# A change to a kernel

A Trainium2 kernel in raw Bass for eight cores. Each change is traced through the code before it is run; then its result is given, and at the end why.

## The inputs

From the reference program:

~~~python
kernel_name = 'mk_rec_standalone_d1_rec_r8_054f4d'
~~~

The reference program's inputs, by name, type and shape, before any split over the cores:

~~~text
r_sequence_ids: int32 [1024, 200]
r_retrieved_indices: int32 [1024, 50]
L0_rec_item_embeddings: float32 [12500, 512]
L0_rec_W_rec: float32 [512, 512]
L0_rec_b_rec: float32 [512]
L0_rec_gate_W: float32 [512, 1024]
L0_rec_gate_b: float32 [512]
L0_rec_proj_W: float32 [12500, 512]
L0_rec_proj_b: float32 [12500]
~~~

## The kernel

This version passes the check below.

~~~python
from contextlib import ExitStack
import concourse.bass as bass
from concourse import mybir
ACT = mybir.ActivationFunctionType
ALU = mybir.AluOpType
F32 = mybir.dt.float32
F32R = mybir.dt.float32r
BF16 = mybir.dt.bfloat16
I32 = mybir.dt.int32
U16 = mybir.dt.uint16
U8 = mybir.dt.uint8
FP8 = mybir.dt.float8e5
P = 128
CORES = 8
BATCH, SEQ, TOPK, ITEMS, HID = 1024, 200, 50, 12500, 512
ROWS = BATCH // CORES
KT = HID // P
HI = -(-(ITEMS + 1) // P)
TILE_HIST, TILE_RETR = SEQ // 2, TOPK // 2
TILE_IDS = TILE_HIST + TILE_RETR
LO_WORDS, HI_WORDS = P // 2, HI // 2
RETR_WEIGHT = 256
FP8_ONE, FP8_RETR_WEIGHT = 0x3C, 0x5C
NO_ITEM = 63 << 8
SIDE, DUP = 4, 4
GROUP_ROWS = 4 * [24] + [16, 8, 4, 4]
GROUP_FIRST = [sum(GROUP_ROWS[:g]) for g in range(len(GROUP_ROWS))]
GROUPS, G = len(GROUP_ROWS), max(GROUP_ROWS)
ONEHOTS = 4
ACT_GROUPS = 4
TABLE_ROWS = 8
TABLE_SPANS = [(g, r, min(r + TABLE_ROWS, GROUP_FIRST[g] + GROUP_ROWS[g]))
               for g in range(GROUPS) for r in range(GROUP_FIRST[g], GROUP_FIRST[g] + GROUP_ROWS[g], TABLE_ROWS)]
TABLES = len(TABLE_SPANS)
TABLE_SLOTS = 3
WARM_UP, BETWEEN, KEEP_BUSY = 31, {0: 4, 1: 4, 2: 4}, 5
NCOL = 512
NBLK = -(-ITEMS // NCOL)
LAST_COLS = ITEMS - (NBLK - 1) * NCOL
BIAS_P, BIAS_N = 125, 100
QUARTERS = 4
QUARTER = P // QUARTERS
BIAS_COLS = NBLK // QUARTERS * NCOL + LAST_COLS
E_UNITS = HI // 2
W_UNITS = NBLK * KT // 2
UNITS = E_UNITS + W_UNITS
RAW, EXTRA, PARTS = 16, 8, 4
TAIL = 2
COUNT_AT = 2
BIAS_STORE, BIAS_LOAD = 20, 36
GATE_AFTER = RAW - 1
EARLY_SPLITS, SPLIT_AT = 1, 1
STAGE = 3
STORES = [sum(i % STAGE == s for i in list(range(NBLK // 2)) + [NBLK // 2 - 1, NBLK // 2]) for s in range(STAGE)]
assert NBLK % QUARTERS == 1 and ROWS == P and TILE_IDS <= P and HI % 2 == 0 and BIAS_P * BIAS_N == ITEMS and TAIL < PARTS
assert SEQ < RETR_WEIGHT and TOPK < RETR_WEIGHT
assert 4 * EXTRA * 2 * HID <= 2 * G * ONEHOTS * 2 * (LO_WORDS + HI_WORDS)
EARLY = (2 * 2 * G * ONEHOTS * (LO_WORDS + HI_WORDS) + 2 * (LO_WORDS + SIDE * HI_WORDS + P + DUP * 2 * ROWS)
         + (2 * 4 + 5 * 2) * 2 * ROWS + 2 * HI * ROWS)
SPARE = EARLY - 4 * (EXTRA * 2 * HID + STAGE * 2 * NCOL + 2 * HID + 5 * KT * ROWS) - 2 * BIAS_COLS
def group_tables(g):
    return [i for i in range(TABLES) if TABLE_SPANS[i][0] == g]
def block_cols(n):
    return NCOL if n < NBLK - 1 else LAST_COLS
def raw_slot(u):
    if u < E_UNITS:
        return u % RAW
    w = (u - E_UNITS) % (RAW + EXTRA)
    return RAW + w if w < EXTRA else (E_UNITS + w - EXTRA) % RAW
def raw_before(u):
    return next((v for v in range(u - 1, -1, -1) if raw_slot(v) == raw_slot(u)), None)
def raw_loads(u):
    return sum(raw_slot(v) == raw_slot(u) for v in range(u + 1))
def load_order():
    order, w = [], E_UNITS
    for u in range(E_UNITS):
        order.append(u)
        if u == GATE_AFTER:
            order.append("gate")
        if u >= RAW + 4 and u % 4 == 0 and w < E_UNITS + EXTRA:
            order.append(w)
            w += 1
    return order + list(range(w, UNITS))
def build(nc, ids, emb, w_rec, b_rec, w_gate, b_gate, w_proj, b_proj, out):
    bias_dram = nc.dram_tensor("bias_dram", (3, ITEMS), BF16, kind="Internal").ap()
    with ExitStack() as ctx:
        def sb(name, shape, dt, stack=ctx):
            return stack.enter_context(nc.sbuf_tensor(name, shape, dt))
        def sem(name):
            return ctx.enter_context(nc.semaphore(name))
        raw = sb("raw", [P, RAW, 2 * HID], F32)
        high = sb("high", [P, PARTS, 2 * HID], F32R)
        low = sb("low", [P, PARTS, 2 * HID], F32R)
        weight = sb("weight", [P, PARTS, 2, 2, ROWS], F32R)
        ident = sb("ident", [P, P], F32)
        ones = sb("ones", [P, P], BF16)
        brec_sb = sb("brec_sb", [P, KT], F32)
        bgate_sb = sb("bgate_sb", [P, KT], F32)
        bias_sb = sb("bias_sb", [P, BIAS_N], F32)
        bias_part = sb("bias_part", [P, 3, BIAS_N], BF16)
        row_i = sb("row_i", [P, 1], I32)
        is_hist = sb("is_hist", [P, 1], F32)
        is_retr = sb("is_retr", [P, 1], F32)
        wrap = sb("wrap", [P, 1], F32)
        bad_hist = sb("bad_hist", [P, 1], F32)
        word_factor = sb("word_factor", [P, 1], F32)
        word_shift = sb("word_shift", [P, 1], F32)
        length = sb("length", [P, 1], F32)
        recip = sb("recip", [P, 1], F32)
        sigmoid_out = sb("sigmoid_out", [P, 1], F32)
        with ExitStack() as early:
            lo_word = sb("lo_word", [P, ONEHOTS, 2 * G, LO_WORDS], U16, early)
            hi_word = sb("hi_word", [P, ONEHOTS, 2 * G // SIDE, HI_WORDS, SIDE], U16, early)
            lo_ramp = sb("lo_ramp", [P, LO_WORDS], U16, early)
            hi_ramp = sb("hi_ramp", [P, HI_WORDS, SIDE], U16, early)
            column = sb("column", [P, P], U16, early)
            lo_runs = sb("lo_runs", [P, 2 * ROWS, DUP], U16, early)
            raw_ids = sb("raw_ids", [P, 2 * ROWS], I32, early)
            from_end = sb("from_end", [P, 2 * ROWS], F32, early)
            no_item = sb("no_item", [P, 2 * ROWS], BF16, early)
            mask = sb("mask", [P, 2, ROWS], BF16, early)
            item = sb("item", [P, 2 * ROWS], U16, early)
            lo_id = sb("lo_id", [P, 2 * ROWS], U16, early)
            hi_id = sb("hi_id", [P, 2 * ROWS], U16, early)
            counts = sb("counts", [P, HI, ROWS], U16, early)
        with ExitStack() as later:
            raw_extra = sb("raw_extra", [P, EXTRA, 2 * HID], F32, later)
            bias_row = sb("bias_row", [P, BIAS_COLS], BF16, later)
            stage = sb("stage", [P, STAGE, 2 * NCOL], F32, later)
            pooled = sb("pooled", [P, HID], F32, later)
            retr = sb("retr", [P, HID], F32, later)
            pooled_t = sb("pooled_t", [P, KT, ROWS], F32, later)
            retr_t = sb("retr_t", [P, KT, ROWS], F32, later)
            user = sb("user", [P, KT, ROWS], F32, later)
            gate = sb("gate", [P, KT, ROWS], F32, later)
            mix = sb("mix", [P, KT, ROWS], F32, later)
            sb("spare", [P, SPARE // 4], F32, later)
            wgate_sb = sb("wgate_sb", [P, 2 * KT, HID], F32, later)
            wrec_sb = sb("wrec_sb", [P, KT, HID], F32, later)
        mix_high, mix_low = (weight[:, slot, :, :, :].rearrange("p t w b -> p (t w) b") for slot in (0, 1))
        psum = ctx.enter_context(nc.psum_tensor("psum", [P, 8, 512], F32))
        hist_sum, retr_sum = psum[:, 0, :], psum[:, 1, :]
        table = psum[:, 2:8, :].rearrange("p (s c) (d n) -> p s (c d) n", s=TABLE_SLOTS, d=TABLE_ROWS // 2)
        valid_count = psum[:, 2, 0:1]
        pooled_turn = psum[:, 2:4, 0:2 * P].rearrange("p h (k b) -> p h k b", k=2)
        retr_turn = psum[:, 4, :].rearrange("p (k b) -> p k b", k=KT)
        user_sum = [psum[:, bank, 0:ROWS] for bank in (5, 6, 7, 0)]
        gate_sum = [psum[:, bank, 0:ROWS] for bank in (1, 2, 3, 4)]
        logits = [psum[:, bank, 0:NCOL] for bank in (5, 6, 7, 0, 1, 2, 3, 4)]
        def raw_of(u):
            s = raw_slot(u)
            return raw[:, s, :] if s < RAW else raw_extra[:, s - RAW, :]
        def width(u):
            return 2 * HID if u < E_UNITS else 2 * block_cols((u - E_UNITS) // 2)
        def cols_of(g):
            return slice(2 * GROUP_FIRST[g], 2 * (GROUP_FIRST[g] + GROUP_ROWS[g]))
        def sets_of(g):
            return 2 * GROUP_ROWS[g] // SIDE
        lo_bytes = lo_word.rearrange("p s c w -> p (s c w)").bitcast(FP8)\
            .rearrange("p (s c v) -> p s c v", s=ONEHOTS, v=P)
        hi_bytes = hi_word.rearrange("p s h j r -> p (s h j r)").bitcast(FP8)\
            .rearrange("p (s h j r c) -> p s h j r c", s=ONEHOTS, h=2 * G // SIDE, r=SIDE, c=2)
        count_bytes = counts.bitcast(U8).rearrange("p h (b c) -> p h c b", c=2)
        ids_loaded = sem("ids_loaded")
        small_loaded = sem("small_loaded")
        raw_loaded = [sem(f"raw_loaded{s}") for s in range(RAW + EXTRA)]
        weights_loaded = sem("weights_loaded")
        bias_stored = sem("bias_stored")
        bias_loaded = sem("bias_loaded")
        stored = [sem(f"stored{s}") for s in range(STAGE)]
        ramps_ready = sem("ramps_ready")
        dve_step = sem("dve_step")
        mask_ready = sem("mask_ready")
        lo_split = sem("lo_split")
        lo_spread = sem("lo_spread")
        hi_compared = sem("hi_compared")
        lo_compared = sem("lo_compared")
        late_hi_ready = sem("late_hi_ready")
        hi_ready = sem("hi_ready")
        lo_ready = sem("lo_ready")
        table_ready = sem("table_ready")
        table_taken = sem("table_taken")
        count_ready = sem("count_ready")
        length_ready = sem("length_ready")
        bias_ready = sem("bias_ready")
        high_ready = sem("high_ready")
        low_ready = sem("low_ready")
        hist_weight_ready = sem("hist_weight_ready")
        retr_weight_ready = sem("retr_weight_ready")
        early_weight_ready = sem("early_weight_ready")
        unit_used = sem("unit_used")
        hist_done = sem("hist_done")
        pooled_ready = sem("pooled_ready")
        pooled_turned = sem("pooled_turned")
        pooled_t_ready = sem("pooled_t_ready")
        retr_ready = sem("retr_ready")
        retr_turned = sem("retr_turned")
        retr_t_ready = sem("retr_t_ready")
        user_done = sem("user_done")
        user_ready = sem("user_ready")
        gate_done = sem("gate_done")
        gate_ready = sem("gate_ready")
        mix_ready = sem("mix_ready")
        block_taken = sem("block_taken")
        block = ctx.enter_context(nc.Block())
        @block.sync
        def _(sp):
            def load_unit(u):
                before = raw_before(u)
                if before is not None:
                    sp.wait_ge(low_ready, before + 1)
                elif raw_slot(u) >= RAW:
                    sp.wait_ge(unit_used, 1)
                src = emb[u] if u < E_UNITS else w_proj[u - E_UNITS]
                sp.dma_start(raw_of(u)[:, 0:width(u)], src[:, 0:width(u)]).then_inc(raw_loaded[raw_slot(u)], 16)
            sp.dma_start(raw_ids[:, :], ids).then_inc(ids_loaded, 16)
            for step in load_order():
                if step == "gate":
                    sp.dma_start(wgate_sb[:, :, :], w_gate).then_inc(weights_loaded, 16)
                    sp.dma_start(wrec_sb[:, :, :], w_rec).then_inc(weights_loaded, 16)
                else:
                    load_unit(step)
                    if step == RAW - 1:
                        sp.dma_start(brec_sb[:, :], b_rec).then_inc(small_loaded, 16)
                        sp.dma_start(bgate_sb[:, :], b_gate).then_inc(small_loaded, 16)
                        sp.dma_start(bias_sb[0:BIAS_P, :], b_proj).then_inc(small_loaded, 16)
        @block.gpsimd
        def _(pool):
            nc.gpsimd.iota(row_i[:, :], pattern=[[0, 1]], base=0, channel_multiplier=1).then_inc(ramps_ready, 1)
            nc.gpsimd.memset(ones[:, :], 1.0).then_inc(ramps_ready, 1)
            nc.gpsimd.iota(hi_ramp[:, :, :], pattern=[[2 * P, HI_WORDS], [0, SIDE]], base=P,
                           channel_multiplier=0).then_inc(ramps_ready, 1)
            nc.gpsimd.iota(lo_ramp[:, :], pattern=[[2, LO_WORDS]], base=1, channel_multiplier=0)\
                .then_inc(ramps_ready, 1)
            nc.gpsimd.iota(column[:, :], pattern=[[1, P]], base=0, channel_multiplier=0).then_inc(ramps_ready, 1)
        @block.scalar
        def _(act):
            def spread_lo(cols):
                nc.scalar.activation(lo_runs[:, cols, :],
                                     lo_id[:, cols].unsqueeze(2).broadcast_to([P, cols.stop - cols.start, DUP]),
                                     ACT.Copy).then_inc(lo_spread, 1)
            def take_table(i):
                _, first, stop = TABLE_SPANS[i]
                act.wait_ge(table_ready, i + 1)
                nc.scalar.activation(
                    counts[:, :, first:stop],
                    table[:, i % TABLE_SLOTS, 0:stop - first, 0:HI].rearrange("p b h -> p h b"),
                    ACT.Copy).then_inc(table_taken, 1)
            def hi_onehots(g):
                act.wait_ge(hi_compared, g + 1)
                words = hi_word[:, g % ONEHOTS, 0:sets_of(g)]
                nc.scalar.activation(words, words, ACT.Relu, scale=word_factor[:, :], bias=word_shift[:, :])\
                    .then_inc(hi_ready, 1)
            def retr_weight(u):
                nc.scalar.activation(weight[:, u % PARTS, :, 1, :], count_bytes[:, 2 * u:2 * u + 2, 1, :],
                                     ACT.Copy).then_inc(retr_weight_ready, 1)
            def split_high(u):
                act.wait_ge(raw_loaded[raw_slot(u)], 16 * raw_loads(u))
                if u >= PARTS:
                    act.wait_ge(unit_used, u - PARTS + 1)
                nc.scalar.activation(high[:, u % PARTS, 0:width(u)], raw_of(u)[:, 0:width(u)],
                                     ACT.Copy).then_inc(high_ready, 1)
            def store_bias():
                act.wait_ge(bias_ready, 1)
                act.dma_start(bias_dram.rearrange("j (p n) -> p j n", p=BIAS_P),
                              bias_part[0:BIAS_P, :, :]).then_inc(bias_stored, 16)
            def load_bias():
                act.wait_ge(bias_stored, 16)
                whole = bias_dram[:, 0:(NBLK - 1) * NCOL].rearrange("j (n c) -> j n c", c=NCOL)
                for r in range(QUARTERS):
                    act.dma_start(bias_row[QUARTER * r:QUARTER * r + 3, 0:NBLK // QUARTERS * NCOL],
                                  whole[:, r::QUARTERS, :]).then_inc(bias_loaded, 16)
                act.dma_start(bias_row[0:3, NBLK // QUARTERS * NCOL:], bias_dram[:, (NBLK - 1) * NCOL:])\
                    .then_inc(bias_loaded, 16)
            def take_logits(n):
                s, half = n // 2 % STAGE, n % 2
                act.wait_ge(unit_used, E_UNITS + (n + 1) * KT // 2)
                if n // 2 >= STAGE and half == 0:
                    act.wait_ge(stored[s], 16 * (n // 2 // STAGE))
                nc.scalar.activation(stage[:, s, half * NCOL:half * NCOL + block_cols(n)], logits[n % 8][:, 0:block_cols(n)],
                                     ACT.Copy).then_inc(block_taken, 1)
            def store(first, blocks):
                s = first // 2 % STAGE
                act.wait_ge(block_taken, first + blocks)
                half, cols = first % 2, sum(block_cols(n) for n in range(first, first + blocks))
                act.dma_start(out[:, first * NCOL:first * NCOL + cols],
                              stage[:, s, half * NCOL:half * NCOL + cols]).then_inc(stored[s], 16)
            act.wait_ge(ramps_ready, 2)
            nc.scalar.activation(sigmoid_out[:, :], ones[:, 0:1], ACT.Sigmoid)
            act.wait_ge(lo_split, 1)
            spread_lo(cols_of(0))
            spread_lo(slice(cols_of(0).stop, 2 * ROWS))
            for g in range(GROUPS):
                if g < ACT_GROUPS:
                    hi_onehots(g)
                if g > 0:
                    for i in group_tables(g - 1):
                        take_table(i)
                if g == SPLIT_AT:
                    for u in range(EARLY_SPLITS):
                        split_high(u)
            for i in group_tables(GROUPS - 1):
                take_table(i)
            act.wait_ge(table_taken, TABLES)
            for u in range(E_UNITS):
                if u >= EARLY_SPLITS:
                    split_high(u)
                    retr_weight(u)
                if u == BIAS_STORE:
                    store_bias()
                if u == BIAS_LOAD:
                    load_bias()
            split_high(E_UNITS)
            split_high(E_UNITS + 1)
            for half in range(2):
                act.wait_ge(pooled_turned, half + 1)
                nc.scalar.activation(pooled_t[:, 2 * half:2 * half + 2, :], pooled_turn[:, half, :, :],
                                     ACT.Copy).then_inc(pooled_t_ready, 1)
            act.wait_ge(unit_used, E_UNITS)
            nc.scalar.activation(retr[:, :], retr_sum, ACT.Copy, scale=1.0 / TOPK).then_inc(retr_ready, 1)
            act.wait_ge(small_loaded, 48)
            for o in range(KT):
                act.wait_ge(user_done, o + 1)
                nc.scalar.activation(user[:, o, :], user_sum[o], ACT.Identity,
                                     bias=brec_sb[:, o:o + 1]).then_inc(user_ready, 1)
                if o == 1:
                    act.wait_ge(retr_turned, 1)
                    nc.scalar.activation(retr_t[:, :, :], retr_turn, ACT.Copy).then_inc(retr_t_ready, 1)
            split_high(E_UNITS + 2)
            split_high(E_UNITS + 3)
            for o in range(KT):
                act.wait_ge(gate_done, o + 1)
                nc.scalar.activation(gate[:, o, :], gate_sum[o], ACT.Sigmoid,
                                     bias=bgate_sb[:, o:o + 1]).then_inc(gate_ready, 1)
            for n in range(NBLK):
                for w in (2 * n + PARTS, 2 * n + PARTS + 1):
                    if w < W_UNITS:
                        split_high(E_UNITS + w)
                    if w == 2 * n + PARTS and n >= 2 and n % 2 == 0 and n < NBLK - 1:
                        store(n - 2, 2)
                take_logits(n)
                if n >= NBLK - 3:
                    store(n, 1)
            for s in range(STAGE):
                act.wait_ge(stored[s], 16 * STORES[s])
        @block.vector
        def _(dve):
            steps = [0]
            def then(ins):
                steps[0] += 1
                ins.then_inc(dve_step, 1)
                dve.wait_ge(dve_step, steps[0])
            def find_items():
                dve.wait_ge(ids_loaded, 16)
                nc.vector.tensor_scalar(from_end[:, :], raw_ids[:, :], 0.0, wrap[:, :], ALU.is_lt, ALU.mult)\
                    .then_inc(dve_step, 1)
                nc.vector.tensor_scalar(no_item[:, :], raw_ids[:, :], 0.0, bad_hist[:, :], ALU.is_equal, ALU.mult)
                steps[0] += 1
                dve.wait_ge(dve_step, steps[0])
                then(nc.vector.scalar_tensor_tensor(raw_ids[:, :], raw_ids[:, :], is_retr[:, :], from_end[:, :],
                                                    ALU.add, ALU.add))
                then(nc.vector.scalar_tensor_tensor(item[:, :], raw_ids[:, :], float(ITEMS), no_item[:, :],
                                                    ALU.min, ALU.max))
            def split_items():
                nc.vector.tensor_scalar(lo_id[:, :], item[:, :], P - 1, None, ALU.bitwise_and).then_inc(lo_split, 1)
                then(nc.vector.tensor_scalar(hi_id[:, :], item[:, :], -P & 0x3FFF, None, ALU.bitwise_and))
            def count_ids():
                nc.vector.tensor_scalar(mask[:, :, :].rearrange("p t (s r) -> p s t r", r=SIDE),
                                        raw_ids[:, :].rearrange("p (s t r) -> p s t r", t=2, r=SIDE),
                                        0.0, None, ALU.not_equal).then_inc(mask_ready, 1)
            def compare_hi(g):
                if g >= ONEHOTS:
                    dve.wait_ge(table_ready, group_tables(g - ONEHOTS)[-1] + 1)
                shape = [P, sets_of(g), HI_WORDS, SIDE]
                ids = hi_id[:, cols_of(g)].rearrange("p (s r) -> p s r", r=SIDE)
                nc.vector.tensor_tensor(hi_word[:, g % ONEHOTS, 0:sets_of(g)],
                                        hi_ramp[:, :, :].unsqueeze(1).broadcast_to(shape),
                                        ids.unsqueeze(2).broadcast_to(shape), ALU.bitwise_xor)\
                    .then_inc(hi_compared, 1)
            def compare_lo(g):
                dve.wait_ge(lo_spread, 1 if g == 0 else 2)
                cols = cols_of(g)
                shape = [P, cols.stop - cols.start, LO_WORDS // DUP, DUP]
                nc.vector.tensor_tensor(
                    lo_word[:, g % ONEHOTS, 0:cols.stop - cols.start, :].rearrange("p c (a b) -> p c a b", b=DUP),
                    lo_ramp[:, :].rearrange("p (a b) -> p a b", b=DUP).unsqueeze(1).broadcast_to(shape),
                    lo_runs[:, cols, :].unsqueeze(2).broadcast_to(shape), ALU.bitwise_xor).then_inc(lo_compared, 1)
            def hi_onehots(g):
                dve.wait_ge(hi_compared, g + 1)
                words = hi_word[:, g % ONEHOTS, 0:sets_of(g)]
                nc.vector.tensor_scalar(words, words, word_factor[:, :], word_shift[:, :], ALU.mult, ALU.add)\
                    .then_inc(late_hi_ready, 1)
            def lo_onehots(g):
                dve.wait_ge(lo_compared, g + 1)
                words = lo_word[:, g % ONEHOTS, 0:2 * GROUP_ROWS[g], :]
                nc.vector.tensor_scalar(words, words, float(-255 * FP8_ONE), float(FP8_ONE << 8), ALU.mult, ALU.add)\
                    .then_inc(lo_ready, 1)
            def hist_weight(u):
                if u >= PARTS:
                    dve.wait_ge(high_ready, u + 1)
                nc.vector.tensor_copy(weight[:, u % PARTS, :, 0, :], count_bytes[:, 2 * u:2 * u + 2, 0, :])\
                    .then_inc(hist_weight_ready, 1)
            def split_low(u):
                dve.wait_ge(high_ready, u + 1)
                nc.vector.tensor_tensor(low[:, u % PARTS, 0:width(u)], raw_of(u)[:, 0:width(u)],
                                        high[:, u % PARTS, 0:width(u)].bitcast(F32), ALU.subtract)\
                    .then_inc(low_ready, 1)
            def split_bias():
                dve.wait_ge(small_loaded, 48)
                whole, parts = bias_sb[0:BIAS_P, :], bias_part[0:BIAS_P, :, :]
                then(nc.vector.tensor_copy(parts[:, 0, :], whole))
                then(nc.vector.tensor_tensor(whole, whole, parts[:, 0, :], ALU.subtract))
                then(nc.vector.tensor_copy(parts[:, 1, :], whole))
                then(nc.vector.tensor_tensor(whole, whole, parts[:, 1, :], ALU.subtract))
                nc.vector.tensor_copy(parts[:, 2, :], whole).then_inc(bias_ready, 1)
            dve.wait_ge(ramps_ready, 1)
            then(nc.vector.tensor_scalar(is_hist[:, :], row_i[:, :], float(TILE_HIST), None, ALU.is_lt))
            then(nc.vector.tensor_scalar(wrap[:, :], is_hist[:, :], float(-ITEMS), float(ITEMS), ALU.mult, ALU.add))
            nc.vector.tensor_scalar(is_retr[:, :], is_hist[:, :], -1.0, 1.0, ALU.mult, ALU.add)
            nc.vector.tensor_scalar(bad_hist[:, :], is_hist[:, :], float(NO_ITEM), None, ALU.mult)
            then(nc.vector.tensor_scalar(word_shift[:, :], is_hist[:, :], float((FP8_ONE - FP8_RETR_WEIGHT) << 8),
                                         float(FP8_RETR_WEIGHT << 8), ALU.mult, ALU.add))
            then(nc.vector.tensor_scalar(word_factor[:, :], word_shift[:, :], -255 / 256 / P, None, ALU.mult))
            find_items()
            split_items()
            dve.wait_ge(ramps_ready, 4)
            compare_hi(0)
            for g in range(GROUPS):
                compare_lo(g)
                if g >= ACT_GROUPS:
                    hi_onehots(g)
                if g + 1 < GROUPS:
                    compare_hi(g + 1)
                lo_onehots(g)
            for u in range(EARLY_SPLITS):
                split_low(u)
            dve.wait_ge(table_taken, TABLES)
            for u in range(E_UNITS):
                hist_weight(u)
                if u < EARLY_SPLITS:
                    nc.vector.tensor_copy(weight[:, u % PARTS, :, 1, :], count_bytes[:, 2 * u:2 * u + 2, 1, :])\
                        .then_inc(early_weight_ready, 1)
                else:
                    split_low(u)
                if u == COUNT_AT:
                    count_ids()
                    dve.wait_ge(ramps_ready, 5)
                    nc.vector.tensor_tensor(ident[:, :], column[:, :], row_i[:, :].broadcast_to([P, P]),
                                            ALU.is_equal)
                if u == COUNT_AT + 4:
                    dve.wait_ge(count_ready, 1)
                    then(nc.vector.tensor_scalar(length[:, :], valid_count, 1.0, None, ALU.max))
                    nc.vector.reciprocal(recip[:, :], length[:, :]).then_inc(length_ready, 1)
                if u == BIAS_STORE - 4:
                    split_bias()
            split_low(E_UNITS)
            split_low(E_UNITS + 1)
            dve.wait_ge(hist_done, 1)
            dve.wait_ge(length_ready, 1)
            for half in range(2):
                cols = slice(half * HID // 2, (half + 1) * HID // 2)
                nc.vector.tensor_scalar(pooled[:, cols], hist_sum[:, cols], recip[:, :], None, ALU.mult)\
                    .then_inc(pooled_ready, 1)
            dve.wait_ge(retr_t_ready, 1)
            for o in range(KT):
                dve.wait_ge(user_ready, o + 1)
                nc.vector.tensor_tensor(mix[:, o, :], user[:, o, :], retr_t[:, o, :], ALU.subtract)\
                    .then_inc(dve_step, 1)
            steps[0] += KT
            split_low(E_UNITS + 2)
            split_low(E_UNITS + 3)
            dve.wait_ge(dve_step, steps[0])
            for o in range(KT):
                dve.wait_ge(gate_ready, o + 1)
                then(nc.vector.tensor_tensor(mix[:, o, :], mix[:, o, :], gate[:, o, :], ALU.mult))
                then(nc.vector.tensor_tensor(mix[:, o, :], mix[:, o, :], retr_t[:, o, :], ALU.add))
                then(nc.vector.tensor_copy(mix_high[:, o, :], mix[:, o, :]))
                nc.vector.tensor_tensor(mix_low[:, o, :], mix[:, o, :], mix_high[:, o, :].bitcast(F32),
                                        ALU.subtract).then_inc(mix_ready, 1)
            for u in range(E_UNITS + PARTS, UNITS):
                split_low(u)
        @block.tensor
        def _(pe):
            def make_tables(g):
                pe.wait_ge(lo_ready, g + 1)
                if g < ACT_GROUPS:
                    pe.wait_ge(hi_ready, g + 1)
                else:
                    pe.wait_ge(late_hi_ready, g - ACT_GROUPS + 1)
                for i in group_tables(g):
                    if i >= TABLE_SLOTS:
                        pe.wait_ge(table_taken, i - TABLE_SLOTS + 1)
                    for row in range(*TABLE_SPANS[i][1:]):
                        b, j = row - GROUP_FIRST[g], row - TABLE_SPANS[i][1]
                        for t in range(2):
                            half, r = 2 * (b // SIDE) + t, b % SIDE
                            last = nc.tensor.matmul(table[:, i % TABLE_SLOTS, j, 0:HI],
                                                    lo_bytes[0:TILE_IDS, g % ONEHOTS, half * SIDE + r, :],
                                                    hi_bytes[0:TILE_IDS, g % ONEHOTS, half, :, r, :],
                                                    start=t == 0, stop=t == 1)
                    last.then_inc(table_ready, 1)
            def sum_unit(u, which):
                if which == 1:
                    if u < EARLY_SPLITS:
                        pe.wait_ge(early_weight_ready, u + 1)
                    else:
                        pe.wait_ge(retr_weight_ready, u - EARLY_SPLITS + 1)
                to = (hist_sum, retr_sum)[which]
                for t in range(2):
                    tile = 2 * u + t
                    for part in (high, low):
                        last = nc.tensor.matmul(
                            to, weight[:, u % PARTS, t, which, :],
                            part[:, u % PARTS, t * HID:(t + 1) * HID],
                            start=tile == 0 and part is high, stop=tile == HI - 1 and part is low)
                return last
            def add_bias(first):
                for n in range(first, min(first + QUARTERS, NBLK)):
                    if n >= len(logits):
                        pe.wait_ge(block_taken, n - len(logits) + 1)
                    rows = slice(QUARTER * (n % QUARTERS), QUARTER * (n % QUARTERS) + 3)
                    col = n // QUARTERS * NCOL
                    nc.tensor.matmul(logits[n % 8][:, 0:block_cols(n)], ones[rows, :],
                                     bias_row[rows, col:col + block_cols(n)], start=True, stop=False)
            def keep_busy(times):
                for _ in range(times):
                    nc.tensor.matmul(hist_sum.rearrange("p (a b) -> p a b", b=P), ones[:, :],
                                     ones[:, :].unsqueeze(1).broadcast_to([P, HID // P, P]), start=True, stop=True)
            pe.wait_ge(ramps_ready, 2)
            keep_busy(WARM_UP)
            for g in range(GROUPS):
                make_tables(g)
                keep_busy(BETWEEN.get(g, 0))
            keep_busy(KEEP_BUSY)
            pe.wait_ge(table_taken, TABLES)
            for u in range(E_UNITS - TAIL):
                pe.wait_ge(low_ready, u + 1)
                pe.wait_ge(hist_weight_ready, u + 1)
                sum_unit(u, 0)
                sum_unit(u, 1).then_inc(unit_used, 1)
                if u == COUNT_AT + 2:
                    pe.wait_ge(mask_ready, 1)
                    nc.tensor.matmul(valid_count, mask[0:TILE_HIST, 0, :], ones[0:TILE_HIST, 0:1], start=True, stop=False)
                    nc.tensor.matmul(valid_count, mask[0:TILE_HIST, 1, :], ones[0:TILE_HIST, 0:1], start=False, stop=True)\
                        .then_inc(count_ready, 1)
            for u in range(E_UNITS - TAIL, E_UNITS):
                pe.wait_ge(low_ready, u + 1)
                pe.wait_ge(hist_weight_ready, u + 1)
                last = sum_unit(u, 0)
            last.then_inc(hist_done, 1)
            for u in range(E_UNITS - TAIL, E_UNITS - 1):
                sum_unit(u, 1).then_inc(unit_used, 1)
            for k in range(KT):
                pe.wait_ge(pooled_ready, k // 2 + 1)
                last = nc.tensor.transpose(pooled_turn[:, k // 2, k % 2, :], pooled[:, k * P:(k + 1) * P], ident[:, :])
                if k % 2 == 1:
                    last.then_inc(pooled_turned, 1)
            sum_unit(E_UNITS - 1, 1).then_inc(unit_used, 1)
            pe.wait_ge(weights_loaded, 32)
            pe.wait_ge(pooled_t_ready, 2)
            for o in range(KT):
                for k in range(KT):
                    last = nc.tensor.matmul(user_sum[o], wrec_sb[:, k, o * P:(o + 1) * P], pooled_t[:, k, :],
                                            start=k == 0, stop=k == KT - 1)
                last.then_inc(user_done, 1)
                if o == 0:
                    pe.wait_ge(retr_ready, 1)
                    for k in range(KT):
                        last = nc.tensor.transpose(retr_turn[:, k, :], retr[:, k * P:(k + 1) * P], ident[:, :])
                    last.then_inc(retr_turned, 1)
            pe.wait_ge(retr_t_ready, 1)
            for o in range(KT):
                for k in range(KT):
                    nc.tensor.matmul(gate_sum[o], wgate_sb[:, KT + k, o * P:(o + 1) * P], retr_t[:, k, :],
                                     start=k == 0, stop=False)
            for o in range(KT):
                for k in range(KT):
                    if o == 0:
                        pe.wait_ge(user_ready, k + 1)
                    last = nc.tensor.matmul(gate_sum[o], wgate_sb[:, k, o * P:(o + 1) * P], user[:, k, :],
                                            start=False, stop=k == KT - 1)
                last.then_inc(gate_done, 1)
            pe.wait_ge(bias_loaded, 16 * (QUARTERS + 1))
            add_bias(0)
            for n in range(NBLK):
                if n % QUARTERS == QUARTERS // 2:
                    add_bias(n + QUARTERS // 2)
                cols, to = block_cols(n), logits[n % 8][:, 0:block_cols(n)]
                for k in range(KT):
                    u, t = E_UNITS + (n * KT + k) // 2, k % 2
                    if n == 0:
                        pe.wait_ge(mix_ready, k + 1)
                    pe.wait_ge(low_ready, u + 1)
                    w_high, w_low = (part[:, u % PARTS, t * cols:(t + 1) * cols] for part in (high, low))
                    nc.tensor.matmul(to, mix_high[:, k, :], w_high, start=False, stop=False)
                    nc.tensor.matmul(to, mix_high[:, k, :], w_low, start=False, stop=False)
                    last = nc.tensor.matmul(to, mix_low[:, k, :], w_high, start=False, stop=k == KT - 1)
                    if t == 1:
                        last.then_inc(unit_used, 1)
def kernel(**inputs):
    import numpy as np
    import concourse.bacc as bacc
    from concourse.bass_utils import run_bass_kernel_spmd
    x = {k: np.asarray(v) for k, v in inputs.items()}
    seq, retr = x["r_sequence_ids"], x["r_retrieved_indices"]
    ids = np.zeros((2, P, BATCH), seq.dtype)
    ids[:, :TILE_HIST] = seq.T.reshape(2, TILE_HIST, BATCH)
    ids[:, TILE_HIST:TILE_IDS] = retr.T.reshape(2, TILE_RETR, BATCH)
    ids = ids.reshape(2, P, CORES, ROWS // SIDE, SIDE).transpose(2, 1, 3, 0, 4).reshape(CORES, P, 2 * ROWS)
    emb = x["L0_rec_item_embeddings"]
    emb_p = np.zeros((HI * P, HID), emb.dtype)
    emb_p[0] = emb[0]
    emb_p[1:1 + ITEMS] = emb
    emb_p = np.ascontiguousarray(emb_p.reshape(E_UNITS, 2, P, HID).transpose(0, 2, 1, 3)).reshape(E_UNITS, P, 2 * HID)
    w_rec = np.ascontiguousarray(x["L0_rec_W_rec"].T.reshape(KT, P, HID).transpose(1, 0, 2))
    w_gate = np.ascontiguousarray(x["L0_rec_gate_W"].T.reshape(2 * KT, P, HID).transpose(1, 0, 2))
    w_t = x["L0_rec_proj_W"].T.reshape(2, 2, P, ITEMS).transpose(0, 2, 1, 3)
    w_proj = np.zeros((W_UNITS, P, 2 * NCOL), w_t.dtype)
    for n in range(NBLK):
        cols = block_cols(n)
        w_proj[2 * n:2 * n + 2, :, :2 * cols] = w_t[..., n * NCOL:n * NCOL + cols].reshape(2, P, 2 * cols)
    shared = {
        "emb": emb_p, "w_rec": w_rec,
        "b_rec": np.ascontiguousarray(x["L0_rec_b_rec"].reshape(KT, P).T), "w_gate": w_gate,
        "b_gate": np.ascontiguousarray(x["L0_rec_gate_b"].reshape(KT, P).T), "w_proj": w_proj,
        "b_proj": np.ascontiguousarray(x["L0_rec_proj_b"].reshape(BIAS_P, BIAS_N)),
    }
    arrays = [{"ids": np.ascontiguousarray(ids[c]), **shared} for c in range(CORES)]
    nc = bacc.Bacc("TRN2", target_bir_lowering=False, num_devices=CORES)
    args = [nc.dram_tensor(n, a.shape, mybir.dt.from_np(a.dtype), kind="ExternalInput").ap()
            for n, a in arrays[0].items()]
    out = nc.dram_tensor("logits", (ROWS, ITEMS), F32, kind="ExternalOutput").ap()
    build(nc, *args, out)
    r = run_bass_kernel_spmd(nc, arrays, core_ids=list(range(CORES)))
    return np.concatenate([r.results[c]["logits"] for c in range(CORES)], axis=0)
~~~

## The check

Each version is built for the chip and then run in the instruction-level simulator with its race detector on. The run must end, and the outputs must be finite and agree with the reference within bounds. A version can fail by a data race, a semaphore race, a deadlock, NaN or inf, wrong values, a read of memory that it has not written, or a refusal by the build. The simulator fills memory that was never written with NaN and refuses most reads of bytes that still belong to an earlier tile.

## Change 1, to the kernel above

~~~diff
--- before.py
+++ after.py
@@ -37,22 +37,24 @@
 NCOL = 512
 NBLK = -(-ITEMS // NCOL)
 LAST_COLS = ITEMS - (NBLK - 1) * NCOL
-BIAS_P, BIAS_N = 125, 100
 QUARTERS = 4
 QUARTER = P // QUARTERS
 BIAS_COLS = NBLK // QUARTERS * NCOL + LAST_COLS
+BIAS_ROWS = QUARTER * (QUARTERS - 1) + 3
 E_UNITS = HI // 2
 W_UNITS = NBLK * KT // 2
 UNITS = E_UNITS + W_UNITS
 RAW, EXTRA, PARTS = 16, 8, 4
 TAIL = 2
 COUNT_AT = 2
-BIAS_STORE, BIAS_LOAD = 20, 36
+BIAS_LOAD, BIAS_PIECE = 21, 1024
+BIAS_PIECES = NBLK // QUARTERS * NCOL // BIAS_PIECE + 1
+BIAS_CUTS = range(14, 14 + 4 * 2 * BIAS_PIECES, 4)
 GATE_AFTER = RAW - 1
 EARLY_SPLITS, SPLIT_AT = 1, 1
 STAGE = 3
 STORES = [sum(i % STAGE == s for i in list(range(NBLK // 2)) + [NBLK // 2 - 1, NBLK // 2]) for s in range(STAGE)]
-assert NBLK % QUARTERS == 1 and ROWS == P and TILE_IDS <= P and HI % 2 == 0 and BIAS_P * BIAS_N == ITEMS and TAIL < PARTS
+assert NBLK % QUARTERS == 1 and ROWS == P and TILE_IDS <= P and HI % 2 == 0 and TAIL < PARTS
 assert SEQ < RETR_WEIGHT and TOPK < RETR_WEIGHT
 assert 4 * EXTRA * 2 * HID <= 2 * G * ONEHOTS * 2 * (LO_WORDS + HI_WORDS)
 EARLY = (2 * 2 * G * ONEHOTS * (LO_WORDS + HI_WORDS) + 2 * (LO_WORDS + SIDE * HI_WORDS + P + DUP * 2 * ROWS)
@@ -82,7 +84,6 @@
             w += 1
     return order + list(range(w, UNITS))
 def build(nc, ids, emb, w_rec, b_rec, w_gate, b_gate, w_proj, b_proj, out):
-    bias_dram = nc.dram_tensor("bias_dram", (3, ITEMS), BF16, kind="Internal").ap()
     with ExitStack() as ctx:
         def sb(name, shape, dt, stack=ctx):
             return stack.enter_context(nc.sbuf_tensor(name, shape, dt))
@@ -96,8 +97,8 @@
         ones = sb("ones", [P, P], BF16)
         brec_sb = sb("brec_sb", [P, KT], F32)
         bgate_sb = sb("bgate_sb", [P, KT], F32)
-        bias_sb = sb("bias_sb", [P, BIAS_N], F32)
-        bias_part = sb("bias_part", [P, 3, BIAS_N], BF16)
+        row_j = sb("row_j", [P, 1], I32)
+        beyond = sb("beyond", [P, 2], F32)
         row_i = sb("row_i", [P, 1], I32)
         is_hist = sb("is_hist", [P, 1], F32)
         is_retr = sb("is_retr", [P, 1], F32)
@@ -138,6 +139,7 @@
             wgate_sb = sb("wgate_sb", [P, 2 * KT, HID], F32, later)
             wrec_sb = sb("wrec_sb", [P, KT, HID], F32, later)
         mix_high, mix_low = (weight[:, slot, :, :, :].rearrange("p t w b -> p (t w) b") for slot in (0, 1))
+        whole_bias, last_bias = stage.rearrange("p s c -> p (s c)"), pooled[:, 0:LAST_COLS]
         psum = ctx.enter_context(nc.psum_tensor("psum", [P, 8, 512], F32))
         hist_sum, retr_sum = psum[:, 0, :], psum[:, 1, :]
         table = psum[:, 2:8, :].rearrange("p (s c) (d n) -> p s (c d) n", s=TABLE_SLOTS, d=TABLE_ROWS // 2)
@@ -147,6 +149,13 @@
         user_sum = [psum[:, bank, 0:ROWS] for bank in (5, 6, 7, 0)]
         gate_sum = [psum[:, bank, 0:ROWS] for bank in (1, 2, 3, 4)]
         logits = [psum[:, bank, 0:NCOL] for bank in (5, 6, 7, 0, 1, 2, 3, 4)]
+        def bias_piece(piece):
+            first = piece * BIAS_PIECE
+            if piece < BIAS_PIECES - 1:
+                whole = whole_bias[0:BIAS_ROWS, first:first + BIAS_PIECE]
+            else:
+                whole = last_bias[0:3, :]
+            return bias_row[0:whole.shape[0], first:first + whole.shape[1]], whole
         def raw_of(u):
             s = raw_slot(u)
             return raw[:, s, :] if s < RAW else raw_extra[:, s - RAW, :]
@@ -165,7 +174,10 @@
         small_loaded = sem("small_loaded")
         raw_loaded = [sem(f"raw_loaded{s}") for s in range(RAW + EXTRA)]
         weights_loaded = sem("weights_loaded")
-        bias_stored = sem("bias_stored")
+        ident_ready = sem("ident_ready")
+        bias_cleared = sem("bias_cleared")
+        bias_rounded = sem("bias_rounded")
+        bias_cut = sem("bias_cut")
         bias_loaded = sem("bias_loaded")
         stored = [sem(f"stored{s}") for s in range(STAGE)]
         ramps_ready = sem("ramps_ready")
@@ -182,7 +194,6 @@
         table_taken = sem("table_taken")
         count_ready = sem("count_ready")
         length_ready = sem("length_ready")
-        bias_ready = sem("bias_ready")
         high_ready = sem("high_ready")
         low_ready = sem("low_ready")
         hist_weight_ready = sem("hist_weight_ready")
@@ -213,6 +224,15 @@
                     sp.wait_ge(unit_used, 1)
                 src = emb[u] if u < E_UNITS else w_proj[u - E_UNITS]
                 sp.dma_start(raw_of(u)[:, 0:width(u)], src[:, 0:width(u)]).then_inc(raw_loaded[raw_slot(u)], 16)
+            def load_bias():
+                sp.wait_ge(bias_cleared, 2)
+                blocks = b_proj[0:(NBLK - 1) * NCOL].rearrange("(n c) -> n c", c=NCOL)
+                for r in range(QUARTERS):
+                    of = blocks[r::QUARTERS, :].unsqueeze(0)
+                    sp.dma_start(whole_bias[QUARTER * r:QUARTER * r + 3, :].rearrange("p (n c) -> p n c", c=NCOL),
+                                 of.broadcast_to([3, NBLK // QUARTERS, NCOL])).then_inc(bias_loaded, 16)
+                sp.dma_start(last_bias[0:3, :],
+                             b_proj[(NBLK - 1) * NCOL:].unsqueeze(0).broadcast_to([3, LAST_COLS])).then_inc(bias_loaded, 16)
             sp.dma_start(raw_ids[:, :], ids).then_inc(ids_loaded, 16)
             for step in load_order():
                 if step == "gate":
@@ -220,10 +240,11 @@
                     sp.dma_start(wrec_sb[:, :, :], w_rec).then_inc(weights_loaded, 16)
                 else:
                     load_unit(step)
+                    if step == BIAS_LOAD:
+                        load_bias()
                     if step == RAW - 1:
                         sp.dma_start(brec_sb[:, :], b_rec).then_inc(small_loaded, 16)
                         sp.dma_start(bgate_sb[:, :], b_gate).then_inc(small_loaded, 16)
-                        sp.dma_start(bias_sb[0:BIAS_P, :], b_proj).then_inc(small_loaded, 16)
         @block.gpsimd
         def _(pool):
             nc.gpsimd.iota(row_i[:, :], pattern=[[0, 1]], base=0, channel_multiplier=1).then_inc(ramps_ready, 1)
@@ -233,6 +254,17 @@
             nc.gpsimd.iota(lo_ramp[:, :], pattern=[[2, LO_WORDS]], base=1, channel_multiplier=0)\
                 .then_inc(ramps_ready, 1)
             nc.gpsimd.iota(column[:, :], pattern=[[1, P]], base=0, channel_multiplier=0).then_inc(ramps_ready, 1)
+            pool.wait_ge(unit_used, 1)
+            pool.wait_ge(ident_ready, 1)
+            nc.gpsimd.memset(whole_bias, 0.0).then_inc(bias_cleared, 1)
+            nc.gpsimd.memset(last_bias, 0.0).then_inc(bias_cleared, 1)
+            pool.wait_ge(bias_loaded, 16 * (QUARTERS + 1))
+            for part in range(3):
+                for piece in range(BIAS_PIECES):
+                    if part > 0:
+                        pool.wait_ge(bias_cut, BIAS_PIECES * (part - 1) + piece + 1)
+                    rounded, whole = bias_piece(piece)
+                    nc.gpsimd.tensor_copy(rounded, whole).then_inc(bias_rounded, 1)
         @block.scalar
         def _(act):
             def spread_lo(cols):
@@ -260,18 +292,6 @@
                     act.wait_ge(unit_used, u - PARTS + 1)
                 nc.scalar.activation(high[:, u % PARTS, 0:width(u)], raw_of(u)[:, 0:width(u)],
                                      ACT.Copy).then_inc(high_ready, 1)
-            def store_bias():
-                act.wait_ge(bias_ready, 1)
-                act.dma_start(bias_dram.rearrange("j (p n) -> p j n", p=BIAS_P),
-                              bias_part[0:BIAS_P, :, :]).then_inc(bias_stored, 16)
-            def load_bias():
-                act.wait_ge(bias_stored, 16)
-                whole = bias_dram[:, 0:(NBLK - 1) * NCOL].rearrange("j (n c) -> j n c", c=NCOL)
-                for r in range(QUARTERS):
-                    act.dma_start(bias_row[QUARTER * r:QUARTER * r + 3, 0:NBLK // QUARTERS * NCOL],
-                                  whole[:, r::QUARTERS, :]).then_inc(bias_loaded, 16)
-                act.dma_start(bias_row[0:3, NBLK // QUARTERS * NCOL:], bias_dram[:, (NBLK - 1) * NCOL:])\
-                    .then_inc(bias_loaded, 16)
             def take_logits(n):
                 s, half = n // 2 % STAGE, n % 2
                 act.wait_ge(unit_used, E_UNITS + (n + 1) * KT // 2)
@@ -306,10 +326,6 @@
                 if u >= EARLY_SPLITS:
                     split_high(u)
                     retr_weight(u)
-                if u == BIAS_STORE:
-                    store_bias()
-                if u == BIAS_LOAD:
-                    load_bias()
             split_high(E_UNITS)
             split_high(E_UNITS + 1)
             for half in range(2):
@@ -318,7 +334,7 @@
                                      ACT.Copy).then_inc(pooled_t_ready, 1)
             act.wait_ge(unit_used, E_UNITS)
             nc.scalar.activation(retr[:, :], retr_sum, ACT.Copy, scale=1.0 / TOPK).then_inc(retr_ready, 1)
-            act.wait_ge(small_loaded, 48)
+            act.wait_ge(small_loaded, 32)
             for o in range(KT):
                 act.wait_ge(user_done, o + 1)
                 nc.scalar.activation(user[:, o, :], user_sum[o], ACT.Identity,
@@ -405,14 +421,12 @@
                 nc.vector.tensor_tensor(low[:, u % PARTS, 0:width(u)], raw_of(u)[:, 0:width(u)],
                                         high[:, u % PARTS, 0:width(u)].bitcast(F32), ALU.subtract)\
                     .then_inc(low_ready, 1)
-            def split_bias():
-                dve.wait_ge(small_loaded, 48)
-                whole, parts = bias_sb[0:BIAS_P, :], bias_part[0:BIAS_P, :, :]
-                then(nc.vector.tensor_copy(parts[:, 0, :], whole))
-                then(nc.vector.tensor_tensor(whole, whole, parts[:, 0, :], ALU.subtract))
-                then(nc.vector.tensor_copy(parts[:, 1, :], whole))
-                then(nc.vector.tensor_tensor(whole, whole, parts[:, 1, :], ALU.subtract))
-                nc.vector.tensor_copy(parts[:, 2, :], whole).then_inc(bias_ready, 1)
+            def cut_bias(step):
+                part, piece = divmod(step, BIAS_PIECES)
+                dve.wait_ge(bias_rounded, step + 1)
+                rounded, whole = bias_piece(piece)
+                nc.vector.scalar_tensor_tensor(whole, rounded, beyond[0:whole.shape[0], part:part + 1], whole,
+                                               ALU.mult, ALU.add).then_inc(bias_cut, 1)
             dve.wait_ge(ramps_ready, 1)
             then(nc.vector.tensor_scalar(is_hist[:, :], row_i[:, :], float(TILE_HIST), None, ALU.is_lt))
             then(nc.vector.tensor_scalar(wrap[:, :], is_hist[:, :], float(-ITEMS), float(ITEMS), ALU.mult, ALU.add))
@@ -446,13 +460,18 @@
                     count_ids()
                     dve.wait_ge(ramps_ready, 5)
                     nc.vector.tensor_tensor(ident[:, :], column[:, :], row_i[:, :].broadcast_to([P, P]),
-                                            ALU.is_equal)
+                                            ALU.is_equal).then_inc(ident_ready, 1)
                 if u == COUNT_AT + 4:
                     dve.wait_ge(count_ready, 1)
                     then(nc.vector.tensor_scalar(length[:, :], valid_count, 1.0, None, ALU.max))
                     nc.vector.reciprocal(recip[:, :], length[:, :]).then_inc(length_ready, 1)
-                if u == BIAS_STORE - 4:
-                    split_bias()
+                if u == COUNT_AT + 1:
+                    then(nc.vector.tensor_scalar(row_j[:, :], row_i[:, :], QUARTER - 1, None, ALU.bitwise_and))
+                    for part in range(2):
+                        then(nc.vector.tensor_scalar(beyond[:, part:part + 1], row_j[:, :], float(part + 1), -1.0,
+                                                     ALU.is_ge, ALU.mult))
+                if u in BIAS_CUTS:
+                    cut_bias(BIAS_CUTS.index(u))
             split_low(E_UNITS)
             split_low(E_UNITS + 1)
             dve.wait_ge(hist_done, 1)
@@ -515,7 +534,7 @@
                             start=tile == 0 and part is high, stop=tile == HI - 1 and part is low)
                 return last
             def add_bias(first):
-                for n in range(first, min(first + QUARTERS, NBLK)):
+                for n in range(first, first + QUARTERS + (first + QUARTERS == NBLK - 1)):
                     if n >= len(logits):
                         pe.wait_ge(block_taken, n - len(logits) + 1)
                     rows = slice(QUARTER * (n % QUARTERS), QUARTER * (n % QUARTERS) + 3)
@@ -580,10 +599,10 @@
                     last = nc.tensor.matmul(gate_sum[o], wgate_sb[:, k, o * P:(o + 1) * P], user[:, k, :],
                                             start=False, stop=k == KT - 1)
                 last.then_inc(gate_done, 1)
-            pe.wait_ge(bias_loaded, 16 * (QUARTERS + 1))
+            pe.wait_ge(bias_rounded, 3 * BIAS_PIECES)
             add_bias(0)
             for n in range(NBLK):
-                if n % QUARTERS == QUARTERS // 2:
+                if n % QUARTERS == QUARTERS // 2 and n + QUARTERS < NBLK:
                     add_bias(n + QUARTERS // 2)
                 cols, to = block_cols(n), logits[n % 8][:, 0:block_cols(n)]
                 for k in range(KT):
@@ -623,7 +642,7 @@
         "emb": emb_p, "w_rec": w_rec,
         "b_rec": np.ascontiguousarray(x["L0_rec_b_rec"].reshape(KT, P).T), "w_gate": w_gate,
         "b_gate": np.ascontiguousarray(x["L0_rec_gate_b"].reshape(KT, P).T), "w_proj": w_proj,
-        "b_proj": np.ascontiguousarray(x["L0_rec_proj_b"].reshape(BIAS_P, BIAS_N)),
+        "b_proj": np.ascontiguousarray(x["L0_rec_proj_b"]),
     }
     arrays = [{"ids": np.ascontiguousarray(ids[c]), **shared} for c in range(CORES)]
     nc = bacc.Bacc("TRN2", target_bir_lowering=False, num_devices=CORES)
~~~

### Trace

1. Diff hunk by hunk.
- Constants: BIAS_P, BIAS_N and BIAS_STORE go; BIAS_ROWS, BIAS_LOAD=21, BIAS_PIECE=1024, BIAS_PIECES and BIAS_CUTS come.
- `bias_dram`, `bias_sb` and `bias_part` go; `row_j` and `beyond` come.
- Views: `whole_bias` is all of `stage`; `last_bias` is `pooled[:, 0:LAST_COLS]`; `bias_piece` pairs them with `bias_row`.
- Semaphores: `bias_stored` and `bias_ready` go; `ident_ready`, `bias_cleared`, `bias_rounded` and `bias_cut` come.
- SP: `load_bias` after step 21, five broadcast loads from `b_proj`; the `bias_sb` load goes.
- Pool: two waits, two memsets, then 12 copies.
- ACT: `store_bias` and `load_bias` go; `small_loaded` becomes 32.
- DVE: `cut_bias` replaces `split_bias`; ident now increments; `row_j` and `beyond` are built at u=3.
- PE: `add_bias` bounds change and it now waits on `bias_rounded`; the host passes a flat `b_proj`.

2. Numbers. HI=98, E_UNITS=49, NBLK=25, LAST_COLS=212, BIAS_COLS=6*512+212=3284. BIAS_ROWS=32*3+3=99. BIAS_PIECES=3072/1024+1=4. BIAS_CUTS=range(14,46,4)=14,18,...,42, eight steps, matching two parts of four pieces. `stage` is 3*1024=3072 columns, so the three whole pieces fit.

3. Arithmetic. For row j of a quarter, `beyond` is -1 in column `part` when j>=part+1, else 0. Row 0 never changes and gives the first rounding. Row 1 loses it once. Row 2 loses two roundings, so three bf16 parts result, as before. The gap rows are zeros from the memset and stay zero. The sums are right.

4. Operands. `scalar_tensor_tensor` has SBUF inputs starting at partition 0 throughout, in one quadrant. Pool touches SBUF only. The DMA source holds 6 blocks per quarter (24/4), broadcast to [3,6,512], and the destination rows have 3072 columns. The increments total 5*16=80, and Pool waits for 80. SBUF use shrinks by about 1000 bytes less a few words. No refusal shows.

5. Could this deadlock? SP waits for `bias_cleared` 2 after loading unit 21. Pool needs `unit_used` 1 and `ident_ready` 1, reached from units 0..2, whose loads were issued before. `cut_bias(0)` at u=14 needs `bias_rounded` 1, hence the loads. Unit 21 reuses slot 5 and waits for `low_ready` 6, reached at u=5. Extra units only enter after step 20 (u=20 loads w=49, slot 16, waiting for `unit_used` 1). The last cut needs `bias_rounded` 8, which needs `bias_cut` 4. No cycle.

6. Which early bytes do the new memsets cover? `early` and `later` overlay one region. Early offsets: lo_word 0..24576, hi_word ..43392, lo_ramp ..43520, hi_ramp ..43912, column ..44168, lo_runs ..46216, raw_ids ..47240, from_end ..48264, no_item ..48776, mask 48776..49288, item ..49800, lo_id ..50312, hi_id ..50824, counts 50824..75912. Later offsets: raw_extra ..32768, bias_row ..39336, stage 39336..51624, pooled 51624..53672. If the allocator pads to 32 bytes, hi_ramp and bias_row both gain 24, so the overlaps near mask and counts stay.

7. `stage` therefore covers hi_word's tail, every buffer from lo_ramp to hi_id (column, raw_ids and `mask` among them) and the first 800 bytes of counts. Question: are all readers finished before `nc.gpsimd.memset(whole_bias, 0.0)`? Its waits are `pool.wait_ge(unit_used, 1)` and `pool.wait_ge(ident_ready, 1)`.
- hi_word: PE's table matmuls precede unit 0 in PE order, and matmuls complete in order. `unit_used` 1 closes it.
- column and raw_ids: read on DVE by ident and `count_ids`, at or before `ident_ready`; the DVE queue is FIFO. Closed.
- counts h 0..3: `hist_weight(0)` and `(1)` precede ident. `retr_weight(1)` precedes `split_high(2)` on ACT, and `split_low(2)` waited for that before ident. Closed.
- `mask`: DVE writes it at u=2. PE reads it in `nc.tensor.matmul(valid_count, mask[0:TILE_HIST, 0, :], ...)` under `if u == COUNT_AT + 2`, i.e. after `sum_unit(4)`. Pool waits only for unit 0's use and ident. PE's side waits for `mask_ready` 1 alone. PE waits for nothing from Pool here, and no Pool wait names `count_ready` or `unit_used` 5. So the memset and this read are unordered.

8. The mask race does not depend on a rare schedule for its existence: ident ends around DVE u=2, while PE must still sum units up to 4, which need `split_low(3)` and `split_low(4)`. The memset may well clear mask bytes first. Then the count is 0, `length` becomes 1 and pooled is scaled wrongly.

9. `last_bias` covers 51624..52472, counts offset 800..1648, at 256 bytes per h: h=3..6. h=6 belongs to unit 3. `hist_weight(3)` on DVE follows ident, with no wait (u<PARTS), and `retr_weight(2)` (h 4,5) and `retr_weight(3)` on ACT follow `split_high(2)`. The Pool memset is unordered with these reads too, though the first memset delays it.

10. End of `last_bias`'s life: Pool's part-2 copy of piece 3 reads `pooled` after `bias_cut` 8 (u=42). DVE overwrites `pooled` after `hist_done` and `length_ready`; neither implies `bias_rounded` 12, and the last DVE wait on it was 8. A further unordered pair, likely harmless in time.

11. `stage` at the end: `take_logits(0)` waits for `unit_used` 51, after PE's `bias_rounded` 12. Closed. PE `add_bias`: calls at n=2,6,...,18 start at 4,8,...,20; first=20 covers 20..24, and n=22 is skipped. Block 24 waits for `block_taken` 17, which is available at n=18 because blocks 0..17 precede it. Closed.

12. Weighing: the build and the waits look sound. The first fault met is the Pool memset over `mask` and early counts while PE, DVE and ACT still read them, with no order on any schedule. Wrong values could follow, but the race detector should report the unordered access first.

Verdict before the run: it fails with a data race (chance of passing: 4 in 100).

### Result

The version failed with a data race.

~~~text
RaceCondition: Single-core race (core 0)
WRITE(pooled) without proper synchronization with prior op READ(counts) which is Activation instruction #29, but this WRITE is only synchronized with Activation instructions through #28.
Prior Instruction I-334 : ACT Activation out=[dt.float32r@weight_set+1152:[[2048, 128], [256, 2], [1, 128]]] in=[dt.uint8@counts_set+1025:[[25088, 128], [2, 256]], 0, 1, 0] func=ActivationFunctionType.Copy  update:S[retr_weight_ready]++1
Current Instruction I-255 :  PL Memset out=[dt.float32@pooled_set:[[512, 128], [1, 212]]] mode=Const constant=0  update:S[bias_cleared]++1
~~~

## Trying a fix

Step 9 found this: the Pool Memset I-255 on `pooled` races with ACT read I-334, `retr_weight(2)` at `counts_set+1025`, because ordering stops at ACT #28. `count_ready` also closes step 7's mask race; waiting for `bias_rounded` 12 closes step 10's.

~~~diff
--- before.py
+++ after.py
@@ -255,5 +255,5 @@
                 .then_inc(ramps_ready, 1)
             nc.gpsimd.iota(column[:, :], pattern=[[1, P]], base=0, channel_multiplier=0).then_inc(ramps_ready, 1)
-            pool.wait_ge(unit_used, 1)
+            pool.wait_ge(count_ready, 1)
             pool.wait_ge(ident_ready, 1)
             nc.gpsimd.memset(whole_bias, 0.0).then_inc(bias_cleared, 1)
@@ -476,4 +476,5 @@
             split_low(E_UNITS + 1)
             dve.wait_ge(hist_done, 1)
+            dve.wait_ge(bias_rounded, 3 * BIAS_PIECES)
             dve.wait_ge(length_ready, 1)
             for half in range(2):
~~~

`count_ready` follows the PE's mask reads and units 0 to 4, whose weights needed `retr_weight(4)` and `hist_weight(4)`; the memsets touch counts only through unit 3. SP loads units 0 to 4 before waiting for `bias_cleared`, so no cycle appears. DVE reaches the `bias_rounded` wait after issuing all eight cuts, so Pool can finish. The remaining risk is a fault in the bias path that the race hid. Chance of passing: 88 in 100.

The patched version passed the check.

The run confirms that both waits together satisfy the check and end without a deadlock; the patched version was not run on a chip. The patch cures the fault and keeps every part of the change. It gives up the overlap of the memsets with units 1 to 4, and DVE now waits for Pool's last rounding before it writes `pooled`. The second wait was not tested alone, so its need rests on the code.

## Why change 1 failed

The rule, from the code and the Trainium skill's overview, is that engines run in parallel and only semaphores order them: a signal from one instruction says nothing of a later one on another engine. Here `ident_ready` carries ACT's order only through `split_high(2)`, which DVE's `split_low(2)` had waited for, and `retr_weight(2)` comes just after it on ACT; `unit_used` 1 covers only unit 0. Before the change, `pooled` was first written after `hist_done` and `stage` after `unit_used` 51, when the readers of the early bytes beneath them had finished. On a chip the memset could zero bytes of `counts` before ACT reads them (not run).

The trace in hindsight. The forecast before the run was right. Step 9 decided it: it names `retr_weight(2)` with h 4 and 5 as unordered with the Pool memset, the very pair reported. Step 12 put `mask` beside the early counts as first met. The message names only the counts pair; the `mask` pair of steps 7 and 8 was not reported, but the code shows it real, and the patched version closes it through `count_ready`. Step 10's late reuse of `pooled` is also real by the code and was not reported; the wait for `bias_rounded` closes it. Step 5's finding of no cycle holds by the printed waits, and the patched version ran to its end.

To carry over. When scratch data moves into a buffer that overlays an earlier one, compute the byte overlap and require that waits or explicit drains put the new write after every remaining read and write of those bytes on each engine, including an instruction issued just after the one whose semaphore is waited on. Check the end of the scratch data's life against the buffer's next writer too.
